# A change to a kernel

A Trainium2 kernel in raw Bass. Each change is traced through the code before it is run; then its result is given, and at the end why.

## The inputs

From the reference program:

~~~python
kernel_name = 'mk_vit_tower_postln_d1_tok_img768_r4_59afe6'
~~~

The reference program's inputs, by name, type and shape:

~~~text
x: float32 [4, 3, 128, 128]
L0_tok_W: float32 [256, 192]
L0_tok_b: float32 [192]
L0_attn_ln_w: float32 [192]
L0_attn_ln_b: float32 [192]
L0_attn_in_proj_w: float32 [768, 192]
L0_attn_conv_w: float32 [384, 1, 4]
L0_attn_conv_b: float32 [384]
L0_attn_x_proj_w: float32 [140, 384]
L0_attn_dt_proj_w: float32 [384, 12]
L0_attn_dt_proj_b: float32 [384]
L0_attn_A_log: float32 [384, 64]
L0_attn_D: float32 [384]
L0_attn_out_proj_w: float32 [192, 384]
L0_ffn_router_w: float32 [64, 192]
L0_ffn_w_gate: float32 [64, 192, 64]
L0_ffn_w_up: float32 [64, 192, 64]
L0_ffn_w_down: float32 [64, 64, 192]
~~~

## The kernel

This version passes the check below. Parts that the changes do not touch are left out, as marked.

~~~python
from contextlib import ExitStack
import concourse.bass as bass
from concourse import mybir
F32 = mybir.dt.float32
BF16 = mybir.dt.bfloat16
I32 = mybir.dt.int32
ALU = mybir.AluOpType
ACT = mybir.ActivationFunctionType
NB = 4
T = 192
TT = 96
E = 192
EK = 96
NC = 3
N = 64
R = 12
CONV = 4
PAIRS = 32
HALF = 32
ROUNDS = 16
PAIR_ROUND = 2
SHIFT = 4
LOOP_END = 9
NEWTON = 3
RSQRT_MAGIC = float(0x5f3759df)
DEG = 8
SUB = 6
RING = 2 * SUB
EPS = 1e-5
def log1p_coefficients():
    import numpy as np
    at = 0.5 + 0.5 * np.cos(np.pi * (np.arange(DEG + 1) + 0.5) / (DEG + 1))
    cheb = np.polynomial.Chebyshev.fit(at, np.log1p(at) / at, DEG, domain=[0, 1])
    return [float(c) for c in cheb.convert(kind=np.polynomial.Polynomial).coef]
DECAY_FIRST = 1
GATE_AFTER = 1
FRONT_STEPS = {
    (9, 0): ["embed"], (10, 1): ["hn_transposed"], (11, 0): ["norm_affine", "in_proj_01"],
    (11, 1): ["take_xz", "in_proj_2"], (12, 0): ["take_z"], (12, 1): ["conv_tanh"], (13, 0): ["x_proj_dt"],
    (13, 1): ["take_dtr", "dt_proj"], (14, 0): ["soft_exp", "x_proj_bc"], (15, 0): ["keep_bc"]}
TAIL_STEPS = {
    (1, 0): ["out_proj"], (2, 0): ["h1_transposed"], (2, 1): ["take_h1T", "router"],
    (3, 0): ["router_exp", "weights_transposed"], (3, 1): ["keep_rw"]}
KEEP_AFTER = (2, 1)
NO_STEPS = {}
VECTOR_FRONT = {
    (10, 0, 0): ["take_h"], (10, 0, 1): ["front_stats"], (10, 0, 2): ["front_mean"], (10, 1, 0): ["front_rsqrt"],
    (10, 1, 1): ["front_norm"], (12, 0, 1): ["conv_0"], (12, 0, 2): ["conv_1"], (12, 1, 0): ["conv_2"],
    (12, 1, 1): ["conv_3"], (12, 1, 2): ["gate"], (13, 0, 1): ["silu_conv"], (14, 0, 2): ["take_v"],
    (14, 1, 0): ["log1p_a"], (14, 1, 1): ["log1p_b"], (14, 1, 2): ["split_b_head"], (15, 0, 0): ["split_b_rest"],
    (15, 0, 1): ["split_c_head"], (15, 0, 2): ["split_c_rest"], (15, 1, 1): ["log1p_c"]}
FRONT_STEPS_1 = {
    (1, 0): ["embed"], (3, 0): ["hn_transposed"], (3, 1): ["norm_affine"], (4, 0): ["in_proj_01"], (4, 1): ["take_xz"],
    (9, 0): ["in_proj_2"], (9, 1): ["take_z"], (11, 0): ["conv_tanh"], (12, 0): ["x_proj_dt"], (12, 1): ["take_dtr"],
    (13, 0): ["dt_proj"], (13, 1): ["soft_exp"], (14, 0): ["x_proj_bc"], (15, 0): ["keep_bc"]}
VECTOR_FRONT_1 = {
    (2, 0, 0): ["take_h"], (2, 0, 1): ["front_stats"], (2, 0, 2): ["front_mean"], (2, 1, 0): ["front_rsqrt"],
    (2, 1, 1): ["front_norm"], (9, 0, 1): ["conv_0"], (9, 1, 0): ["conv_1"], (9, 1, 2): ["conv_2"],
    (10, 0, 1): ["conv_3"], (10, 1, 1): ["gate"], (11, 1, 1): ["silu_conv"], (14, 0, 0): ["take_v"],
    (14, 0, 2): ["log1p_a"], (14, 1, 1): ["log1p_b"], (14, 1, 2): ["split_b_head"], (15, 0, 0): ["split_b_rest"],
    (15, 0, 1): ["split_c_head"], (15, 0, 2): ["split_c_rest"], (15, 1, 1): ["log1p_c"]}
VECTOR_TAIL = {
    (0, 1, 2): ["take_y"], (1, 1, 1): ["residual"], (1, 1, 2): ["tail_stats"], (2, 0, 0): ["tail_mean"],
    (2, 0, 1): ["tail_rsqrt"], (2, 0, 2): ["tail_norm"], (3, 0, 1): ["top_8"], (3, 0, 2): ["top_8_mask"],
    (3, 1, 0): ["route"], (3, 1, 2): ["split_weights"]}
VECTOR_FINISH = {
    (4, 0, 2): ["take_sum"], (4, 1, 0): ["finish_stats"], (4, 1, 1): ["finish_mean"], (4, 1, 2): ["finish_rsqrt",
    "finish_norm"]}
def vit_mamba_moe(nc, x, tok_w, tok_b, ln_w, ln_b, in_w, conv_w, conv_b, xp_w, dtp_w, dtp_b, a_log, d_skip, out_w,
                  router_w, wgu, wd, ident, eye3, out):
    with ExitStack() as ctx:
        def sb(name, shape, dt=F32):
            return ctx.enter_context(nc.sbuf_tensor(name, shape, dt))
        def bank(name, dt=F32):
            return ctx.enter_context(nc.psum_tensor(name, [128, 512], dt))
        def sem(name):
            return ctx.enter_context(nc.semaphore(name))
# ... lines 78 to 107 left out
        zth = sb("zth", [128, NC, T])
        gate_new = sb("gate_new", [128, NC, T])
        gate = sb("gate", [128, NC, T])
        cacc = sb("cacc", [128, NC, T])
        cth = sb("cth", [128, NC, T])
        xs_new = sb("xs_new", [128, NC, T])
        xs = sb("xs", [128, NC, T])
        dtr = sb("dtr", [R, T])
        vabs = sb("vabs", [128, NC, T])
        vexp = sb("vexp", [128, NC, T])
        vmax = sb("vmax", [128, NC, T])
        poly = sb("poly", [128, NC, T])
        dt = sb("dt", [128, NC, T])
        u = sb("u", [128, NC, T])
        bc_new = sb("bc_new", [96, 4, T], BF16)
        bc_split = sb("bc_split", [96, 8, T], BF16)
        bc_rest = sb("bc_rest", [96, 4, T])
        yt = sb("yt", [128, NC, T])
        yg = sb("yg", [128, NC, T])
        res = sb("res", [TT, 2, E])
        h1n = sb("h1n", [TT, 2, E])
        h1Tn = sb("h1Tn", [EK, 2, T])
        h1 = sb("h1", [TT, 2, E])
        h1T = sb("h1T", [EK, 4, T])
        logit = sb("logit", [TT, 2, 64])
# ... lines 133 to 145 left out
        da = sb("da", [128, RING, 2, T])
# ... lines 147 to 158 left out
        hm = sb("hm", [128, 2, T])
        pF = [bank("pF0"), bank("pF1")]
        pB, pC = bank("pB"), bank("pC")
        pY = ctx.enter_context(nc.psum_tensor("pY", [128, 2, 512], F32))
        pG = bank("pG")
        pM = bank("pM")
        def y_of(c):
            return pY[:, c // 2, (c % 2) * T:(c % 2) * T + T]
        def pair(ap, w=T):
            return ap[:, 0:2 * w].rearrange("p (a t) -> p a t", a=2)
        names = """w_embed w_in_proj w_x_proj w_tail x_in zeros_set pad_set da_reset a_exp a_ready sel_ready embed_done hn_ready hnT_done
            hnT_ready in_done xc_copied z_tanh gate_ready conv_ready conv_tanh xs_ready xp_done dtr_ready bc_ready bc_taken kept dtp_done
            vabs_ready vexp_ready vmax_ready u_ready b_filled c_filled b_copied c_copied dbx_done dbx_pool_done da_ready scan_done
            hc_done y_added y_taken yg_ready op_done h1n_ready h1T_done h1T_ready rt_done logit_ready nmax_ready lexp_ready
            wrep_ready wT_done rwn_ready rw_kept h1T_kept h1_kept sum_taken gu_loaded0 gu_loaded1 gu_loaded2 gu_loaded3 dn_loaded0 dn_loaded1 dn_loaded2 dn_loaded3 gu_done dn_done rw_filled
            rw_copied g_tanh hm1_done hm2_done hm_ready out_ready stored settled
            front_v split_v tail_v finish_v""".split()
        s = {n: sem(n) for n in names}
        WEIGHTS = {"w_embed": [(tokw, tok_w), (tokb, tok_b), (idn, ident), (eye, eye3)],
                   "w_in_proj": [(inw, in_w), (lnw, ln_w), (lnb, ln_b), (convw, conv_w), (convb, conv_b)],
                   "w_x_proj": [(xpw, xp_w), (dtw, dtp_w), (dtb, dtp_b), (alog, a_log)],
                   "w_tail": [(outw, out_w), (rw_w, router_w), (dsk, d_skip)]}
        def weights_wait(engine, b, group):
            if isinstance(b, int) and b == 0:
                engine.wait_ge(s[group], 16 * len(WEIGHTS[group]))
        def load_weights(engine, large):
            for group, loads in WEIGHTS.items():
                for n, (dst, src) in enumerate(loads):
                    if (n == 0) == large:
                        engine.dma_start(dst[tuple(slice(None) for _ in dst.shape)], src).then_inc(s[group], 16)
# ... lines 189 to 191 left out
        class Half:
            def __init__(self, b, i, j, r, scan=True, before=True, moe=True, ahead=True, drain=True, last=False,
                         steps=()):
                self.b, self.i, self.j = b, i, j
# ... lines 196 to 208 left out
                self.bank = pB if j == 1 and not scan else pG
            def at(self, *where):
                return isinstance(self.i, int) and (self.i, self.j) == where
        def stages(engine, half, parts):
            def step(name, b):
                if name in parts:
                    parts[name](b)
            def head(b, scan=True, tail=True, experts="on", front=(NO_STEPS, NO_STEPS)):
                for i in range(SHIFT + 1):
                    for j in range(2):
                        half(Half(b, i, j, i % 2, scan=scan, before=tail if i == 0 else scan,
                                  moe=experts == "on" or (experts == "start" and i == SHIFT),
                                  ahead=experts == "on" or (experts == "start" and i >= SHIFT - 1),
                                  drain=experts == "on",
                                  steps=[(VECTOR_TAIL, b - 1)] * tail + [(VECTOR_FINISH, b - 2)] * (experts == "on") +
                                  [(front[1], b + 1)]))
                        if tail:
                            for name in TAIL_STEPS.get((i, j), ()):
                                step(name, b - 1)
                        for name in front[0].get((i, j), ()):
                            step(name, b + 1)
                        if scan and (i, j) == (KEEP_AFTER if tail else (0, 1)):
                            step("keep", b)
                if tail:
                    step("keep_h1", b - 1)
                if experts == "on":
                    step("store", b - 2)
            def rest(b, moe=True, front=(FRONT_STEPS, VECTOR_FRONT)):
                with engine.Fori(0, (LOOP_END - SHIFT - 1) // 2) as turn:
                    for p in range(2):
                        for j in range(2):
                            half(Half(b, turn * 2 + (SHIFT + 1 + p), j, (SHIFT + 1 + p) % 2, moe=moe, ahead=moe, drain=moe))
                for i in range(LOOP_END, ROUNDS):
                    for j in range(2):
                        half(Half(b, i, j, i % 2, moe=moe, ahead=moe, drain=moe,
                                  last=not front and (i, j) == (ROUNDS - 1, 1),
                                  steps=[(front[1], b + 1)] if front else []))
                        if front:
                            for name in front[0].get((i, j), ()):
                                step(name, b + 1)
                step("flush", b)
                if front:
                    step("dt_u", b + 1)
            def experts_alone(b):
                with engine.Fori(0, ROUNDS // 2 - 1) as turn:
                    for p in range(2):
                        for j in range(2):
                            half(Half(b + 1, turn * 2 + (SHIFT + 1 + p), j, (SHIFT + 1 + p) % 2, scan=False, before=False))
                for j in range(2):
                    half(Half(b + 1, SHIFT + ROUNDS - 1, j, (SHIFT + 1) % 2, scan=False, before=False, ahead=False))
                step("drain", b)
                for names in VECTOR_FINISH.values():
                    for name in names:
                        step(name, b)
                step("store", b)
            for names in list(FRONT_STEPS.values()) + list(VECTOR_FRONT.values()):
                for name in names:
                    step(name, 0)
            step("dt_u", 0)
            step("first", 0)
            head(0, tail=False, experts="off", front=(FRONT_STEPS_1, VECTOR_FRONT_1))
            rest(0, moe=False, front=(FRONT_STEPS_1, VECTOR_FRONT_1))
            head(1, experts="start")
            with engine.Fori(1, NB - 1) as b:
                rest(b)
                head(b + 1)
            rest(NB - 1, front=None)
            head(NB, scan=False)
            experts_alone(NB - 1)
        class Steps:
            def __init__(self, engine, name, per):
                self.engine, self.sem, self.per, self.n = engine, s[name], per, 0
            def begin(self, b):
                self.base, self.n = b * self.per, 0
            def done(self, ins):
                ins.then_inc(self.sem, 1)
                self.n += 1
            def wait(self):
                self.engine.wait_ge(self.sem, self.base + self.n)
            def end(self):
                assert self.n == self.per, (self.n, self.per)
        def split3_head(engine, parts, rest, src, st):
            st.done(engine.tensor_copy(parts[0:96], src))
            st.wait()
            st.done(engine.tensor_tensor(rest[0:96], src, parts[0:96], ALU.subtract))
        def split3_rest(engine, parts, rest, st):
            st.wait()
            st.done(engine.tensor_copy(parts[32:64], rest[32:64]))
            st.done(engine.tensor_copy(parts[64:96], rest[64:96]))
            st.wait()
            return engine.tensor_tensor(parts[64:96], rest[64:96], parts[64:96], ALU.subtract)
        @block.sync
        def _(sp):
            sp.dma_start(xb[:, :, :], x[0]).then_inc(s["x_in"], 16)
            load_weights(sp, True)
            def load_x(b):
                sp.wait_ge(s["embed_done"], b)
                sp.dma_start(xb[:, :, :].rearrange("p k t -> p (k t)"),
                             x.rearrange("b p k t -> p b (k t)")[:, bass.ds(b, 1), :]).then_inc(s["x_in"], 16)
            def load_experts(b):
                with sp.Fori(0, ROUNDS // 2) as turn:
                    for j in range(4):
                        k = turn * 4 + j
                        sp.wait_ge(s["gu_done"], b * PAIRS + (k + 1))
                        sp.dma_start(gu_w[:, j].rearrange("p k g c -> p (k g c)"),
                                     wgu[:, bass.ds(k, 1), :]).then_inc(s[f"gu_loaded{j}"], 16)
                        sp.wait_ge(s["dn_done"], b * PAIRS + (k + 1))
                        sp.dma_start(dn_w[:, j, :], wd[:, bass.ds(k, 1), :]).then_inc(s[f"dn_loaded{j}"], 16)
            load_x(1)
            with sp.Fori(0, NB - 2) as b:
                load_x(b + 2)
                load_experts(b)
            load_experts(NB - 2)
            load_experts(NB - 1)
            sp.wait_ge(s["stored"], 16 * NB)
# ... lines 324 to 364 left out
            def dt_proj(b):
                pe.wait_ge(s["dtr_ready"], b + 1)
                for c in range(NC):
                    o = pF[c // 2][:, (c % 2) * T:(c % 2) * T + T]
                    mm = pe.matmul(o, dtw[:, c * 128:(c + 1) * 128], dtr[:, :], start=True, stop=True)
                mm.then_inc(s["dtp_done"], 1)
# ... lines 371 to 380 left out
            def fill_b(b, i, j, parity):
                pe.wait_ge(s["b_copied"], BC0 + b * PAIRS + i * 2 + j)
                spread(0, i, j, pB, parity).then_inc(s["b_filled"], 1)
            def fill_c(b, i, j, parity):
                pe.wait_ge(s["c_copied"], CC0 + b * PAIRS + i * 2 + j)
                spread(1, i, j, pC, parity).then_inc(s["c_filled"], 1)
# ... lines 387 to 402 left out
            def zero_y(b):
                if not isinstance(b, int) or b > 0:
                    pe.wait_ge(s["y_taken"], b * 3)
                for k in range(2):
                    pe.matmul(pY[:, k, 0:2 * T], zero_w[:, :], zero_x[:, :], start=True, stop=True)
# ... lines 408 to 427 left out
            def down(b, q, j, rq):
                pe.wait_ge(s[f"dn_loaded{rq * 2 + j}"], b * (ROUNDS * 8) + (q - rq) * 8 + 16)
                pe.wait_ge(s["hm_ready"], HM0 + 1 + b * PAIRS + q * 2 + j)
                for t in range(2):
                    mm = pe.matmul(pM[0:TT, t * E:(t + 1) * E], hm[:, j, t * TT:(t + 1) * TT], dn_w[:, rq * 2 + j, :],
                                   start=False, stop=False, skip_group_check=True)
                mm.then_inc(s["dn_done"], 1)
            def zero_moe(b):
                if not isinstance(b, int) or b > 0:
                    pe.wait_ge(s["sum_taken"], b)
                pe.matmul(pM[0:TT, 0:2 * E], zero_w[:, 0:TT], zero_x[:, :], start=True, stop=True)
            def half(h):
                b, i, j = h.b, h.i, h.j
                if j == 0:
                    after = (b, i, 1)
                elif h.at(ROUNDS - 1, 1):
                    after = (b + 1, 0, 0)
                else:
                    after = (b, i + 1, 0)
                if h.next:
                    if h.at(ROUNDS - 1, 1):
                        pe.wait_ge(s["bc_taken"], b + 2)
                    fill_b(*after, after[0] % 2)
                if h.moe and j == 0:
                    if h.scan:
                        pe.wait_ge(s["c_copied"], CC0 + 1 + b * PAIRS + i * 2)
                    else:
                        pe.wait_ge(s["rw_copied"], RC0 + h.mb * ROUNDS + h.q)
                    expert_weights(h.mb, h.q, h.mb % 2)
                if h.scan and h.at(1, 0):
                    zero_y(b)
                if h.before:
                    if isinstance(i, int) and i == 0:
                        add_y(b - 1, ROUNDS - 1, j, 1)
                    else:
                        add_y(b, i - 1, j, 1 - h.r)
                if h.next:
                    if h.moe and j == 0:
                        pe.wait_ge(s["rw_copied"], RC0 + 1 + h.mb * ROUNDS + h.q)
                    fill_c(*after, after[0] % 2)
                alone = not h.scan
                if alone:
                    if j == 0:
                        gate_up(h.mb, h.q, 1, h.rq, h.mb % 2, True)
                    elif h.at(SHIFT - 1, 1):
                        gate_up(h.mb + 1, 0, 0, 0, (h.mb + 1) % 2, True)
                    elif h.ahead:
                        gate_up(h.mb, h.q + 1, 0, 1 - h.rq, h.mb % 2, True)
                if j == 0:
                    if h.drain:
                        if h.at(SHIFT, 0):
                            down(h.mb - 1, ROUNDS - 1, 1, 1)
                        else:
                            down(h.mb, h.q - 1, 1, 1 - h.rq)
                    if h.moe and not alone:
                        gate_up(h.mb, h.q, 1, h.rq, h.mb % 2)
                else:
                    if h.moe:
                        if h.at(SHIFT, 1):
                            zero_moe(h.mb)
                        down(h.mb, h.q, 0, h.rq)
                    if h.ahead and not alone:
                        if h.at(SHIFT - 1, 1):
                            gate_up(h.mb + 1, 0, 0, 0, (h.mb + 1) % 2)
                        else:
                            gate_up(h.mb, h.q + 1, 0, 1 - h.rq, h.mb % 2)
            def first_bc(b):
                pe.wait_ge(s["sel_ready"], 2)
                pe.wait_ge(s["bc_taken"], b + 1)
                fill_b(b, 0, 0, 0)
                fill_c(b, 0, 0, 0)
# ... lines 499 to 529 left out
            def in_proj_01(b):
                in_proj(b, 0)
                in_proj(b, 1)
            def in_proj_2(b):
                in_proj(b, 2)
            def drain(b):
                down(b, ROUNDS - 1, 1, 1)
# ... lines 537 to 543 left out
        def _(act):
            def norm_affine(b):
                weights_wait(act, b, "w_in_proj")
                act.wait_ge(s["hnT_done"], b + 1)
                for k in range(2):
                    act.activation(hnT[:, k, :], pF[1][0:EK, k * T:(k + 1) * T], ACT.Identity,
                                   bias=lnb[:, k:k + 1], scale=lnw[:, k:k + 1]).then_inc(s["hnT_ready"], 1)
# ... lines 551 to 557 left out
            def take_z(b):
                act.wait_ge(s["in_done"], b * 3 + 3)
                act.activation(zth[:, 1:3, :], pair(pF[0]), ACT.Tanh, scale=0.5).then_inc(s["z_tanh"], 1)
            def conv_tanh(b):
                act.wait_ge(s["conv_ready"], b * 3 + 3)
                act.activation(cth[:, :, :], cacc[:, :, :], ACT.Tanh, scale=0.5).then_inc(s["conv_tanh"], 1)
            def take_dtr(b):
                act.wait_ge(s["xp_done"], b * 3 + 1)
                act.activation(dtr[:, :], pF[1][0:R, 0:T], ACT.Copy).then_inc(s["dtr_ready"], 1)
            def soft_exp(b):
                weights_wait(act, b, "w_x_proj")
                act.wait_ge(s["dtp_done"], b + 1)
                for c in range(NC):
                    act.activation(vabs[:, c, :], pF[c // 2][:, (c % 2) * T:(c % 2) * T + T], ACT.Abs,
                                   bias=dtb[:, c:c + 1]).then_inc(s["vabs_ready"], 1)
                act.wait_ge(s["vabs_ready"], b * 3 + 3)
                act.activation(vexp[:, :, :], vabs[:, :, :], ACT.Exp, scale=-1.0).then_inc(s["vexp_ready"], 1)
            def decay(b, i, j, r, c):
                v = b * (ROUNDS * SUB) + i * SUB + (j * 3 + c)
                act.wait_ge(s["scan_done"], 1 + v)
                for e in range(2):
                    act.activation(da[:, r * SUB + j * 3 + c, e, 1:T], dt[:, c, 1:T], ACT.Exp,
                                   scale=aneg[:, c, bass.ds(i * 4 + j * 2 + e, 1)]).then_inc(s["da_ready"], 1)
            def copy_b(b, i, j, r):
                k = b * PAIRS + i * 2 + j
                act.wait_ge(s["b_filled"], 1 + k)
                act.wait_ge(s["dbx_done"], DBX0 + (b * ROUNDS + i - 2) * (SUB - 1) + (3, 5)[j])
                if j == 1:
                    act.wait_ge(s["dbx_pool_done"], PD0 + b * ROUNDS + i - 1)
                act.activation(bbc[:, r * 2 + j, :, :], pair(pB), ACT.Copy).then_inc(s["b_copied"], 1)
            def copy_c(b, i, j, r):
                k = b * PAIRS + i * 2 + j
                act.wait_ge(s["c_filled"], 1 + k)
                act.wait_ge(s["hc_done"], 3 + k * 3)
                act.activation(cbc[:, r * 2 + j, :, :], pair(pC), ACT.Copy).then_inc(s["c_copied"], 1)
            def copy_weights(b, q, rq):
                act.wait_ge(s["rw_filled"], b * ROUNDS + q + 1)
                act.wait_ge(s["hm_ready"], b * PAIRS + q * 2)
                act.activation(rwb[:, rq * 2:rq * 2 + 2, :], pair(pC), ACT.Copy).then_inc(s["rw_copied"], 1)
            def gate_tanh(b, k, j, bank_):
                act.wait_ge(s["gu_done"], GU0 + 1 + b * PAIRS + k)
                act.activation(gth[:, j, :], bank_[:, 0:T], ACT.Tanh, scale=0.5).then_inc(s["g_tanh"], 1)
            def half(h):
                if h.scan and h.at(0, 0):
                    act.wait_ge(s["u_ready"], h.b + 1)
                    for c in range(NC):
                        decay(h.b, 0, 0, 0, c)
                ahead = []
                if h.scan and h.j == 0:
                    ahead = [(h.b, h.i, 1, h.r, c) for c in range(NC)]
                elif h.scan and not h.at(ROUNDS - 1, 1):
                    ahead = [(h.b, h.i + 1, 0, 1 - h.r, c) for c in range(NC)]
                for unit in ahead[:DECAY_FIRST]:
                    decay(*unit)
                if h.moe:
                    if h.j == 0:
                        copy_weights(h.mb, h.q, h.rq)
                    gate_tanh(h.mb, h.k, h.j, h.bank)
                for unit in ahead[DECAY_FIRST:]:
                    decay(*unit)
                if h.next:
                    if h.j == 0:
                        copy_bc(h.b, h.i, 1, h.r)
                    elif h.at(ROUNDS - 1, 1):
                        copy_bc(h.b + 1, 0, 0, 0)
                    else:
                        copy_bc(h.b, h.i + 1, 0, 1 - h.r)
            def copy_bc(b, i, j, r):
                copy_b(b, i, j, r)
                copy_c(b, i, j, r)
            def first_a(b):
                act.activation(alog[:, :, :], alog[:, :, :], ACT.Exp).then_inc(s["a_exp"], 1)
                act.wait_ge(s["a_exp"], 1)
                act.mul(aneg[:, :, :], alog[:, :, :], -1.0).then_inc(s["a_ready"], 1)
                act.wait_ge(s["a_ready"], 1)
                act.wait_ge(s["da_reset"], 1)
                copy_bc(0, 0, 0, 0)
            def keep(b):
                act.wait_ge(s["u_ready"], b + 1)
                if not isinstance(b, int) or b > 0:
                    act.wait_ge(s["yg_ready"], b)
                    act.wait_ge(s["h1n_ready"], b * 2)
                for new, old in ((xs_new, xs), (gate_new, gate), (h_new, h)):
                    act.activation(old[:, :, :], new[:, :, :], ACT.Copy).then_inc(s["kept"], 1)
            def keep_bc(b):
                act.wait_ge(s["bc_ready"], b * 2 + 2)
                if not isinstance(b, int) or b > 1:
                    act.wait_ge(s["c_filled"], (b - 1) * PAIRS)
                act.activation(bc_split[:, bass.ds((b % 2) * 4, 4), :], bc_new[:, :, :], ACT.Copy).then_inc(s["bc_taken"], 1)
            def keep_rw(b):
                act.wait_ge(s["rwn_ready"], b + 1)
                if not isinstance(b, int) or b > 1:
                    act.wait_ge(s["rw_filled"], (b - 1) * ROUNDS)
                act.activation(rw_split[:, bass.ds((b % 2) * 2, 2), :], rw_new[:, :, :], ACT.Copy).then_inc(s["rw_kept"], 1)
            def keep_h1(b):
                act.wait_ge(s["h1n_ready"], b * 2 + 2)
                if not isinstance(b, int) or b > 0:
                    act.wait_ge(s["sum_taken"], b)
                act.activation(h1[:, :, :], h1n[:, :, :], ACT.Copy).then_inc(s["h1_kept"], 1)
            def take_h1T(b):
                act.wait_ge(s["h1T_done"], b + 1)
                act.activation(h1Tn[:, :, :], pair(pF[1][0:EK, :]), ACT.Copy).then_inc(s["h1T_ready"], 1)
                if not isinstance(b, int) or b > 1:
                    act.wait_ge(s["gu_done"], GU0 + (b - 1) * PAIRS)
                act.activation(h1T[:, bass.ds((b % 2) * 2, 2), :], pair(pF[1][0:EK, :]), ACT.Copy).then_inc(s["h1T_kept"], 1)
            def router_exp(b):
                act.wait_ge(s["logit_ready"], b + 1)
                act.wait_ge(s["nmax_ready"], b + 1)
                for t in range(2):
                    act.activation(lexp[:, t, :], logit[:, t, :], ACT.Exp,
                                   bias=nmax[:, t:t + 1]).then_inc(s["lexp_ready"], 1)
            def store(b):
                act.wait_ge(s["out_ready"], b * 2 + 2)
                act.dma_start(out_v[:, bass.ds(b * 2, 2), :], outb[:, :, :]).then_inc(s["stored"], 16)
            parts = {"first": first_a, "norm_affine": norm_affine, "take_xz": take_xz, "take_z": take_z, "conv_tanh": conv_tanh,
                     "take_dtr": take_dtr, "soft_exp": soft_exp, "keep_bc": keep_bc, "keep": keep, "take_h1T": take_h1T,
                     "router_exp": router_exp, "keep_rw": keep_rw, "keep_h1": keep_h1, "store": store}
            load_weights(act, False)
            stages(act, half, parts)
        @block.vector
        def _(dve):
            NORM = 2 * 2 + 3 + 3 * NEWTON
            f = Steps(dve, "front_v", NORM + 1 + 9 + 1 + 1 + DEG + 1)
            g = Steps(dve, "split_v", 8)
            w = Steps(dve, "tail_v", 1 + NORM + 2 + 2 + 1 + 2 + 1 + 4)
            e = Steps(dve, "finish_v", NORM)
            def settle():
                dve.sem_inc(s["settled"], 1)
            def norm_stats(kind, src, st):
                st.wait()
                for t in range(2):
                    st.done(dve.bn_stats(stats[kind][:, t, :], src[:, t, :]))
            def norm_mean(kind, st):
                st.wait()
                settle()
                for t in range(2):
                    st.done(dve.bn_aggr(mv[kind][:, t, :], stats[kind][:, t, :]))
                st.wait()
                st.done(dve.tensor_scalar(var[kind][:, :], mv[kind][:, :, 1], EPS, None, ALU.add))
            def norm_rsqrt(kind, st):
                r, nw, v = rstd[kind], newton[kind], var[kind]
                st.wait()
                st.done(dve.tensor_single_scalar(r[:, :].bitcast(I32), v[:, :].bitcast(I32), 1, ALU.logical_shift_right))
                st.wait()
                st.done(dve.tensor_scalar(r[:, :].bitcast(I32), r[:, :].bitcast(I32), -1.0, RSQRT_MAGIC, ALU.mult, ALU.add))
                for _ in range(NEWTON):
                    st.wait()
                    st.done(dve.tensor_tensor(nw[:, :], r[:, :], r[:, :], ALU.mult))
                    st.wait()
                    st.done(dve.scalar_tensor_tensor(nw[:, :], nw[:, :], -0.5, v[:, :], ALU.mult, ALU.mult))
                    st.wait()
                    st.done(dve.scalar_tensor_tensor(r[:, :], nw[:, :], 1.5, r[:, :], ALU.add, ALU.mult))
            def norm_apply(kind, src, dst, st, ready):
                st.wait()
                for t in range(2):
                    dve.tensor_scalar(dst[:, t, :], src[:, t, :], mv[kind][:, t, 0:1], rstd[kind][:, t:t + 1],
                                      ALU.subtract, ALU.mult).then_inc(s[ready], 1)
            def front_stats(b):
                norm_stats("front", h_new, f)
            def front_mean(b):
                norm_mean("front", f)
            def front_rsqrt(b):
                norm_rsqrt("front", f)
            def front_norm(b):
                norm_apply("front", h_new, hn, f, "hn_ready")
            def tail_stats(b):
                norm_stats("tail", res, w)
            def tail_mean(b):
                norm_mean("tail", w)
            def tail_rsqrt(b):
                norm_rsqrt("tail", w)
            def tail_norm(b):
                if not isinstance(b, int) or b > 0:
                    dve.wait_ge(s["h1_kept"], b)
                norm_apply("tail", res, h1n, w, "h1n_ready")
            def finish_mean(b):
                norm_mean("finish", e)
            def finish_rsqrt(b):
                norm_rsqrt("finish", e)
            def finish_norm(b):
                if not isinstance(b, int) or b > 0:
                    dve.wait_ge(s["stored"], b * 16)
                norm_apply("finish", ores, outb, e, "out_ready")
                e.end()
# ... lines 742 to 748 left out
            def take_gate(b):
                dve.wait_ge(s["z_tanh"], b * 2 + 1)
                dve.scalar_tensor_tensor(gate_new[:, 0, :], zth[:, 0, :], 1.0, pF[1][:, T:2 * T], ALU.add,
                                         ALU.mult).then_inc(s["gate_ready"], 1)
                dve.wait_ge(s["z_tanh"], b * 2 + 2)
                for c in (1, 2):
                    dve.scalar_tensor_tensor(gate_new[:, c, :], zth[:, c, :], 1.0, pF[0][:, (c - 1) * T:c * T], ALU.add,
                                             ALU.mult).then_inc(s["gate_ready"], 1)
            def conv(b, k):
                if k == 0:
# ... lines 759 to 761 left out
                else:
                    f.wait()
                for c in range(NC):
                    tap, wk = xpad[:, c, k:k + T], convw[:, c, k:k + 1]
# ... lines 766 to 769 left out
                    else:
                        dve.scalar_tensor_tensor(cacc[:, c, :], tap, wk, cacc[:, c, :], ALU.mult,
                                                 ALU.add).then_inc(s["conv_ready"], 1)
            def silu_conv(b):
                dve.wait_ge(s["conv_tanh"], b + 1)
                f.done(dve.tensor_scalar(cth[:, :, :], cth[:, :, :], 0.5, 0.5, ALU.mult, ALU.add))
                f.wait()
                dve.tensor_tensor(xs_new[:, :, :], cth[:, :, :], cacc[:, :, :], ALU.mult).then_inc(s["xs_ready"], 1)
            def take_v(b):
                weights_wait(dve, b, "w_x_proj")
                dve.wait_ge(s["vabs_ready"], b * 3 + 3)
                for c in range(NC):
                    dve.tensor_scalar(vmax[:, c, :], pF[c // 2][:, (c % 2) * T:(c % 2) * T + T],
                                      dtb[:, c:c + 1], 0.0, ALU.add, ALU.max).then_inc(s["vmax_ready"], 1)
            def log1p(b, part):
                if part == 0:
                    dve.wait_ge(s["vexp_ready"], b + 1)
                    f.done(dve.tensor_scalar(poly[:, :, :], vexp[:, :, :], LOG1P_Q[-1], None, ALU.mult))
                for k in list(range(DEG - 1, -1, -1))[(0, 2, 5)[part]:(2, 5, 8)[part]]:
                    f.wait()
                    f.done(dve.scalar_tensor_tensor(poly[:, :, :], poly[:, :, :], LOG1P_Q[k], vexp[:, :, :], ALU.add,
                                                    ALU.mult))
            def split_head(b, q):
                if q == 0:
                    g.begin(b)
                    if not isinstance(b, int) or b > 0:
                        dve.wait_ge(s["bc_taken"], b)
                dve.wait_ge(s["xp_done"], b * 3 + 2 + q)
                split3_head(dve, bc_new[:, 2 * q:2 * q + 2], bc_rest[:, 2 * q:2 * q + 2], pair(pF[q][0:96, :]), g)
            def split_rest(b, q):
                split3_rest(dve, bc_new[:, 2 * q:2 * q + 2], bc_rest[:, 2 * q:2 * q + 2], g).then_inc(s["bc_ready"], 1)
            def flush(b):
                recur(b, ROUNDS - 1, 1, NC - 1, 1)
            def dt_u(b):
                f.wait()
                dve.wait_ge(s["vmax_ready"], b * 3 + 3)
                if not isinstance(b, int) or b > 0:
                    dve.wait_ge(s["da_ready"], b * (ROUNDS * SUB * 2))
                    dve.wait_ge(s["dbx_done"], DBX0 + b * (ROUNDS * (SUB - 1)))
                    dve.wait_ge(s["dbx_pool_done"], PD0 + b * ROUNDS)
                f.done(dve.tensor_tensor(dt[:, :, :], poly[:, :, :], vmax[:, :, :], ALU.add))
                f.wait()
                dve.tensor_tensor(u[:, :, :], dt[:, :, :], xs_new[:, :, :], ALU.mult).then_inc(s["u_ready"], 1)
                f.end()
            def products(b, i, j, c, r):
                m = j * 3 + c
                v = b * (ROUNDS * SUB) + i * SUB + m
                slot = r * 2 + j
                if c == 0:
                    dve.wait_ge(s["b_copied"], BC0 + 1 + b * PAIRS + i * 2 + j)
                dve.wait_ge(s["scan_done"], SCAN0 - 1 + v)
                dve.tensor_tensor(pair(dbx[:, m % 2, :]), u[:, c:c + 1, :].to_broadcast([128, 2, T]), bbc[:, slot],
                                  ALU.mult).then_inc(s["dbx_done"], 1)
            def recur(b, i, j, c, r):
                m = j * 3 + c
                v = b * (ROUNDS * SUB) + i * SUB + m
                if m == SUB - 1:
                    product, at = dbx_pool, r
                    dve.wait_ge(s["dbx_pool_done"], PD0 + 1 + b * ROUNDS + i)
                else:
                    product, at = dbx, m % 2
                    dve.wait_ge(s["dbx_done"], DBX0 + 1 + (b * ROUNDS + i) * (SUB - 1) + m)
                dve.wait_ge(s["da_ready"], 2 + v * 2)
                dve.wait_ge(s["hc_done"], 1 + v)
                dve.tensor_tensor_scan(hs[:, r * SUB + m].rearrange("p a t -> p (a t)"),
                                       da[:, r * SUB + m].rearrange("p a t -> p (a t)"),
                                       product[:, at, :], 0.0, ALU.mult, ALU.add).then_inc(s["scan_done"], 1)
            def gate_product(b, k, j, bank_):
                dve.wait_ge(s["g_tanh"], 1 + b * PAIRS + k)
                dve.scalar_tensor_tensor(hm1[:, j, :], gth[:, j, :], 1.0, bank_[:, 0:T], ALU.add,
                                         ALU.mult).then_inc(s["hm1_done"], 1)
                dve.wait_ge(s["hm1_done"], 1 + b * PAIRS + k)
                dve.wait_ge(s["hm_ready"], HM0 - 1 + b * PAIRS + k)
                dve.tensor_tensor(hm2[:, j, :], hm1[:, j, :], bank_[:, 256:256 + T], ALU.mult).then_inc(s["hm2_done"], 1)
            def between(h, c):
                for table, image in h.steps:
                    for name in table.get((h.i, h.j, c), ()):
                        parts[name](image)
            def half(h):
                b, i, j = h.b, h.i, h.j
                if h.scan:
                    if h.at(0, 0):
                        dve.wait_ge(s["u_ready"], b + 1)
                    for c in range(NC):
                        if (j, c) != (1, NC - 1):
                            products(b, i, j, c, h.r)
                        if c > 0:
                            recur(b, i, j, c - 1, h.r)
                        elif j == 1:
                            recur(b, i, 0, NC - 1, h.r)
                        elif not h.at(0, 0):
                            recur(b, i - 1, 1, NC - 1, 1 - h.r)
                        if c == GATE_AFTER and h.moe:
                            gate_product(h.mb, h.k, j, h.bank)
                        between(h, c)
                else:
                    gate_product(h.mb, h.k, j, h.bank)
                    for c in range(NC):
                        between(h, c)
            def take_y(b):
                w.begin(b)
                weights_wait(dve, b, "w_tail")
                dve.wait_ge(s["y_added"], YA0 + (b + 1) * (ROUNDS * SUB))
                dve.wait_ge(s["kept"], b * 3 + 3)
                for c in range(NC):
# ... lines 875 to 877 left out
                dve.scalar_tensor_tensor(yg[:, :, :], yt[:, :, :], 0.5, gate[:, :, :], ALU.mult,
                                         ALU.mult).then_inc(s["yg_ready"], 1)
            def residual(b):
                dve.wait_ge(s["op_done"], b + 1)
                w.done(dve.scalar_tensor_tensor(res[:, :, :], h[:, :, :], 2.0, pair(pF[0][0:TT, :]), ALU.mult, ALU.add))
            def top_8(b):
# ... lines 884 to 888 left out
                for t in range(2):
                    w.done(dve.max(top8[:, t, :], logit[:, t, :]))
                w.wait()
                dve.tensor_scalar(nmax[:, :], top8[:, :, 0], -1.0, None, ALU.mult).then_inc(s["nmax_ready"], 1)
            def top_8_mask(b):
                for t in range(2):
                    w.done(dve.match_replace(lrest[:, t, :], top8[:, t, :], logit[:, t, :], -3.0e38))
                w.wait()
                w.done(dve.tensor_tensor(lmask[:, :, :], lrest[:, :, :], logit[:, :, :], ALU.not_equal))
            def route(b):
                w.wait()
                dve.wait_ge(s["lexp_ready"], b * 2 + 2)
                for t in range(2):
                    w.done(dve.scalar_tensor_tensor(lmask[:, t, :], lmask[:, t, :], 1.0, lexp[:, t, :], ALU.mult, ALU.mult,
                                                    accum_out=wsum[:, t:t + 1]))
                w.wait()
                w.done(dve.reciprocal(winv[:, :], wsum[:, :]))
                w.wait()
                for t in range(2):
                    dve.tensor_scalar(wrep[:, t],
                                      lmask[:, t, :].rearrange("p (a o e) -> p a o e", a=2, o=1).to_broadcast([TT, 2, 3, HALF]),
                                      winv[:, t:t + 1], 0.5, ALU.mult, ALU.mult).then_inc(s["wrep_ready"], 1)
            def split_weights(b):
                dve.wait_ge(s["wT_done"], b + 1)
# ... lines 913 to 917 left out
            def take_sum(b):
                dve.wait_ge(s["dn_done"], DN0 + (b + 1) * PAIRS)
                dve.wait_ge(s["h1_kept"], b + 1)
                dve.tensor_tensor(ores[:, :, :], h1[:, :, :], pair(pM[0:TT, :]), ALU.add).then_inc(s["sum_taken"], 1)
            def finish_stats(b):
                e.begin(b)
                dve.wait_ge(s["sum_taken"], b + 1)
                for t in range(2):
                    e.done(dve.bn_stats(stats["finish"][:, t, :], ores[:, t, :]))
            dve.memset(zero_w[:, :], 0.0)
            dve.memset(zero_x[:, :], 0.0).then_inc(s["zeros_set"], 1)
            dve.memset(xpad[:, :, 0:CONV - 1], 0.0).then_inc(s["pad_set"], 1)
            dve.memset(da[:, :, :, 0:1], 0.0).then_inc(s["da_reset"], 1)
            dve.wait_ge(s["w_embed"], 16 * len(WEIGHTS["w_embed"]))
            for sel, copies in ((sel_state, 128), (sel_expert, 64)):
                dve.tensor_copy(sel[:, :, :], eye[:, :].rearrange("p (a o) -> p a o", o=1).to_broadcast([96, HALF, copies])
                                ).then_inc(s["sel_ready"], 1)
            parts = {"take_h": take_h, "front_stats": front_stats, "front_mean": front_mean, "front_rsqrt": front_rsqrt,
                     "front_norm": front_norm, "gate": take_gate,
                     "conv_0": lambda b: conv(b, 0), "conv_1": lambda b: conv(b, 1), "conv_2": lambda b: conv(b, 2),
                     "conv_3": lambda b: conv(b, 3), "silu_conv": silu_conv, "take_v": take_v,
                     "log1p_a": lambda b: log1p(b, 0), "log1p_b": lambda b: log1p(b, 1), "log1p_c": lambda b: log1p(b, 2),
                     "split_b_head": lambda b: split_head(b, 0), "split_b_rest": lambda b: split_rest(b, 0),
                     "split_c_head": lambda b: split_head(b, 1), "split_c_rest": lambda b: split_rest(b, 1),
                     "flush": flush, "dt_u": dt_u, "take_y": take_y, "residual": residual, "tail_stats": tail_stats,
                     "tail_mean": tail_mean, "tail_rsqrt": tail_rsqrt, "tail_norm": tail_norm, "top_8": top_8,
                     "top_8_mask": top_8_mask, "route": route, "split_weights": split_weights, "take_sum": take_sum,
                     "finish_stats": finish_stats, "finish_mean": finish_mean, "finish_rsqrt": finish_rsqrt,
                     "finish_norm": finish_norm}
            stages(dve, half, parts)
        @block.gpsimd
        def _(pool):
            for name, n in (("dbx_done", DBX0), ("dbx_pool_done", PD0), ("scan_done", SCAN0), ("hc_done", HC0), ("y_added", YA0),
                            ("b_copied", BC0), ("c_copied", CC0), ("rw_copied", RC0), ("gu_done", GU0), ("dn_done", DN0),
                            ("hm2_done", HM20), ("hm_ready", HM0)):
                pool.sem_inc(s[name], n)
            def weigh(b, k, j, rq):
                pool.wait_ge(s["rw_copied"], RC0 + 1 + b * ROUNDS + (k - j) // 2)
                pool.wait_ge(s["hm2_done"], HM20 + 1 + b * PAIRS + k)
                pool.wait_ge(s["dn_done"], DN0 - 1 + b * PAIRS + k)
                pool.tensor_tensor(hm[:, j, :], hm2[:, j, :], rwb[:, rq * 2 + j, :], ALU.mult).then_inc(s["hm_ready"], 1)
            def half(h):
                b, i, j = h.b, h.i, h.j
                if h.scan and j == 1:
                    v = b * (ROUNDS * SUB) + i * SUB
                    pool.wait_ge(s["u_ready"], b + 1)
                    pool.wait_ge(s["b_copied"], BC0 + 1 + b * PAIRS + i * 2 + 1)
                    pool.wait_ge(s["scan_done"], SCAN0 - SUB + v)
                    pool.tensor_tensor(pair(dbx_pool[:, h.r, :]), u[:, NC - 1:NC, :].to_broadcast([128, 2, T]),
                                       bbc[:, h.r * 2 + 1], ALU.mult).then_inc(s["dbx_pool_done"], 1)
                if h.scan:
                    pool.wait_ge(s["c_copied"], CC0 + 1 + b * PAIRS + i * 2 + j)
                    for c in range(NC):
                        m = h.r * SUB + j * 3 + c
                        v = b * (ROUNDS * SUB) + i * SUB + (j * 3 + c)
                        pool.wait_ge(s["scan_done"], SCAN0 + 1 + v)
                        pool.wait_ge(s["y_added"], 1 + v)
                        pool.tensor_tensor(hc[:, m], hs[:, m], cbc[:, h.r * 2 + j], ALU.mult).then_inc(s["hc_done"], 1)
                if h.moe:
                    weigh(h.mb, h.k, j, h.rq)
            stages(pool, half, {})
LOG1P_Q = log1p_coefficients()
def kernel(**inputs):
# ... lines 981 to 986 left out
    def chunks(w, n):
        return w.reshape(n, w.shape[0] // n, *w.shape[1:]).swapaxes(0, 1)
# ... lines 989 to 992 left out
    arrays = {
# ... lines 994 to 1011 left out
        "eye3": np.tile(np.eye(HALF, dtype=np.float32), (3, 1)),
# ... lines 1013 to 1015 left out
    aps = {k: nc.dram_tensor(k, v.shape, mb.dt.from_np(v.dtype), kind="ExternalInput").ap() for k, v in arrays.items()}
    out = nc.dram_tensor("out", (NB, T, E), F32, kind="ExternalOutput").ap()
# ... lines 1018 to 1021 left out
~~~

## The check

Each version is built for the chip and then run in the instruction-level simulator with its race detector on. The run must end, and the outputs must be finite and agree with the reference within bounds. A version can fail by a data race, a semaphore race, a deadlock, NaN or inf, wrong values, a read of memory that it has not written, or a refusal by the build. The simulator fills memory that was never written with NaN and refuses most reads of bytes that still belong to an earlier tile.

## Change 1, to the kernel above

~~~diff
--- before.py
+++ after.py
@@ -48,7 +48,7 @@
     (10, 1, 1): ["front_norm"], (12, 0, 1): ["conv_0"], (12, 0, 2): ["conv_1"], (12, 1, 0): ["conv_2"],
     (12, 1, 1): ["conv_3"], (12, 1, 2): ["gate"], (13, 0, 1): ["silu_conv"], (14, 0, 2): ["take_v"],
     (14, 1, 0): ["log1p_a"], (14, 1, 1): ["log1p_b"], (14, 1, 2): ["split_b_head"], (15, 0, 0): ["split_b_rest"],
-    (15, 0, 1): ["split_c_head"], (15, 0, 2): ["split_c_rest"], (15, 1, 1): ["log1p_c"]}
+    (15, 0, 1): ["split_c_head"], (15, 0, 2): ["split_c_rest"], (15, 1, 0): ["log1p_c"], (15, 1, 1): ["take_dt"]}
 FRONT_STEPS_1 = {
     (1, 0): ["embed"], (3, 0): ["hn_transposed"], (3, 1): ["norm_affine"], (4, 0): ["in_proj_01"], (4, 1): ["take_xz"],
     (9, 0): ["in_proj_2"], (9, 1): ["take_z"], (11, 0): ["conv_tanh"], (12, 0): ["x_proj_dt"], (12, 1): ["take_dtr"],
@@ -58,7 +58,7 @@
     (2, 1, 1): ["front_norm"], (9, 0, 1): ["conv_0"], (9, 1, 0): ["conv_1"], (9, 1, 2): ["conv_2"],
     (10, 0, 1): ["conv_3"], (10, 1, 1): ["gate"], (11, 1, 1): ["silu_conv"], (14, 0, 0): ["take_v"],
     (14, 0, 2): ["log1p_a"], (14, 1, 1): ["log1p_b"], (14, 1, 2): ["split_b_head"], (15, 0, 0): ["split_b_rest"],
-    (15, 0, 1): ["split_c_head"], (15, 0, 2): ["split_c_rest"], (15, 1, 1): ["log1p_c"]}
+    (15, 0, 1): ["split_c_head"], (15, 0, 2): ["split_c_rest"], (15, 1, 0): ["log1p_c"], (15, 1, 1): ["take_dt"]}
 VECTOR_TAIL = {
     (0, 1, 2): ["take_y"], (1, 1, 1): ["residual"], (1, 1, 2): ["tail_stats"], (2, 0, 0): ["tail_mean"],
     (2, 0, 1): ["tail_rsqrt"], (2, 0, 2): ["tail_norm"], (3, 0, 1): ["top_8"], (3, 0, 2): ["top_8_mask"],
@@ -117,7 +117,7 @@
         vexp = sb("vexp", [128, NC, T])
         vmax = sb("vmax", [128, NC, T])
         poly = sb("poly", [128, NC, T])
-        dt = sb("dt", [128, NC, T])
+        dt = sb("dt", [128, 2 * NC, T])
         u = sb("u", [128, NC, T])
         bc_new = sb("bc_new", [96, 4, T], BF16)
         bc_split = sb("bc_split", [96, 8, T], BF16)
@@ -168,7 +168,7 @@
             return ap[:, 0:2 * w].rearrange("p (a t) -> p a t", a=2)
         names = """w_embed w_in_proj w_x_proj w_tail x_in zeros_set pad_set da_reset a_exp a_ready sel_ready embed_done hn_ready hnT_done
             hnT_ready in_done xc_copied z_tanh gate_ready conv_ready conv_tanh xs_ready xp_done dtr_ready bc_ready bc_taken kept dtp_done
-            vabs_ready vexp_ready vmax_ready u_ready b_filled c_filled b_copied c_copied dbx_done dbx_pool_done da_ready scan_done
+            vabs_ready vexp_ready vmax_ready dt_ready u_ready b_filled c_filled b_copied c_copied dbx_done dbx_pool_done da_ready scan_done
             hc_done y_added y_taken yg_ready op_done h1n_ready h1T_done h1T_ready rt_done logit_ready nmax_ready lexp_ready
             wrep_ready wT_done rwn_ready rw_kept h1T_kept h1_kept sum_taken gu_loaded0 gu_loaded1 gu_loaded2 gu_loaded3 dn_loaded0 dn_loaded1 dn_loaded2 dn_loaded3 gu_done dn_done rw_filled
             rw_copied g_tanh hm1_done hm2_done hm_ready out_ready stored settled
@@ -248,7 +248,7 @@
                                 step(name, b + 1)
                 step("flush", b)
                 if front:
-                    step("dt_u", b + 1)
+                    step("take_u", b + 1)
             def experts_alone(b):
                 with engine.Fori(0, ROUNDS // 2 - 1) as turn:
                     for p in range(2):
@@ -264,7 +264,7 @@
             for names in list(FRONT_STEPS.values()) + list(VECTOR_FRONT.values()):
                 for name in names:
                     step(name, 0)
-            step("dt_u", 0)
+            step("take_u", 0)
             step("first", 0)
             head(0, tail=False, experts="off", front=(FRONT_STEPS_1, VECTOR_FRONT_1))
             rest(0, moe=False, front=(FRONT_STEPS_1, VECTOR_FRONT_1))
@@ -575,8 +575,9 @@
             def decay(b, i, j, r, c):
                 v = b * (ROUNDS * SUB) + i * SUB + (j * 3 + c)
                 act.wait_ge(s["scan_done"], 1 + v)
+                of_chunk = dt[:, bass.ds((b % 2) * NC + c, 1), 1:T].rearrange("p a t -> p (a t)")
                 for e in range(2):
-                    act.activation(da[:, r * SUB + j * 3 + c, e, 1:T], dt[:, c, 1:T], ACT.Exp,
+                    act.activation(da[:, r * SUB + j * 3 + c, e, 1:T], of_chunk, ACT.Exp,
                                    scale=aneg[:, c, bass.ds(i * 4 + j * 2 + e, 1)]).then_inc(s["da_ready"], 1)
             def copy_b(b, i, j, r):
                 k = b * PAIRS + i * 2 + j
@@ -598,14 +599,13 @@
                 act.wait_ge(s["gu_done"], GU0 + 1 + b * PAIRS + k)
                 act.activation(gth[:, j, :], bank_[:, 0:T], ACT.Tanh, scale=0.5).then_inc(s["g_tanh"], 1)
             def half(h):
-                if h.scan and h.at(0, 0):
-                    act.wait_ge(s["u_ready"], h.b + 1)
-                    for c in range(NC):
-                        decay(h.b, 0, 0, 0, c)
                 ahead = []
                 if h.scan and h.j == 0:
                     ahead = [(h.b, h.i, 1, h.r, c) for c in range(NC)]
-                elif h.scan and not h.at(ROUNDS - 1, 1):
+                elif h.next and h.at(ROUNDS - 1, 1):
+                    act.wait_ge(s["dt_ready"], h.b + 2)
+                    ahead = [(h.b + 1, 0, 0, 0, c) for c in range(NC)]
+                elif h.next:
                     ahead = [(h.b, h.i + 1, 0, 1 - h.r, c) for c in range(NC)]
                 for unit in ahead[:DECAY_FIRST]:
                     decay(*unit)
@@ -632,6 +632,9 @@
                 act.wait_ge(s["a_ready"], 1)
                 act.wait_ge(s["da_reset"], 1)
                 copy_bc(0, 0, 0, 0)
+                act.wait_ge(s["dt_ready"], 1)
+                for c in range(NC):
+                    decay(0, 0, 0, 0, c)
             def keep(b):
                 act.wait_ge(s["u_ready"], b + 1)
                 if not isinstance(b, int) or b > 0:
@@ -677,7 +680,7 @@
         @block.vector
         def _(dve):
             NORM = 2 * 2 + 3 + 3 * NEWTON
-            f = Steps(dve, "front_v", NORM + 1 + 9 + 1 + 1 + DEG + 1)
+            f = Steps(dve, "front_v", NORM + 1 + 9 + 1 + 1 + DEG)
             g = Steps(dve, "split_v", 8)
             w = Steps(dve, "tail_v", 1 + NORM + 2 + 2 + 1 + 2 + 1 + 4)
             e = Steps(dve, "finish_v", NORM)
@@ -800,17 +803,21 @@
                 split3_rest(dve, bc_new[:, 2 * q:2 * q + 2], bc_rest[:, 2 * q:2 * q + 2], g).then_inc(s["bc_ready"], 1)
             def flush(b):
                 recur(b, ROUNDS - 1, 1, NC - 1, 1)
-            def dt_u(b):
+            def take_dt(b):
                 f.wait()
                 dve.wait_ge(s["vmax_ready"], b * 3 + 3)
+                if not isinstance(b, int) or b > 1:
+                    dve.wait_ge(s["da_ready"], (b - 1) * (ROUNDS * SUB * 2))
+                dve.tensor_tensor(dt[:, bass.ds((b % 2) * NC, NC), :], poly[:, :, :], vmax[:, :, :],
+                                  ALU.add).then_inc(s["dt_ready"], 1)
+                f.end()
+            def take_u(b):
+                dve.wait_ge(s["dt_ready"], b + 1)
                 if not isinstance(b, int) or b > 0:
-                    dve.wait_ge(s["da_ready"], b * (ROUNDS * SUB * 2))
                     dve.wait_ge(s["dbx_done"], DBX0 + b * (ROUNDS * (SUB - 1)))
                     dve.wait_ge(s["dbx_pool_done"], PD0 + b * ROUNDS)
-                f.done(dve.tensor_tensor(dt[:, :, :], poly[:, :, :], vmax[:, :, :], ALU.add))
-                f.wait()
-                dve.tensor_tensor(u[:, :, :], dt[:, :, :], xs_new[:, :, :], ALU.mult).then_inc(s["u_ready"], 1)
-                f.end()
+                dve.tensor_tensor(u[:, :, :], dt[:, bass.ds((b % 2) * NC, NC), :], xs_new[:, :, :],
+                                  ALU.mult).then_inc(s["u_ready"], 1)
             def products(b, i, j, c, r):
                 m = j * 3 + c
                 v = b * (ROUNDS * SUB) + i * SUB + m
@@ -939,7 +946,7 @@
                      "log1p_a": lambda b: log1p(b, 0), "log1p_b": lambda b: log1p(b, 1), "log1p_c": lambda b: log1p(b, 2),
                      "split_b_head": lambda b: split_head(b, 0), "split_b_rest": lambda b: split_rest(b, 0),
                      "split_c_head": lambda b: split_head(b, 1), "split_c_rest": lambda b: split_rest(b, 1),
-                     "flush": flush, "dt_u": dt_u, "take_y": take_y, "residual": residual, "tail_stats": tail_stats,
+                     "flush": flush, "take_dt": take_dt, "take_u": take_u, "take_y": take_y, "residual": residual, "tail_stats": tail_stats,
                      "tail_mean": tail_mean, "tail_rsqrt": tail_rsqrt, "tail_norm": tail_norm, "top_8": top_8,
                      "top_8_mask": top_8_mask, "route": route, "split_weights": split_weights, "take_sum": take_sum,
                      "finish_stats": finish_stats, "finish_mean": finish_mean, "finish_rsqrt": finish_rsqrt,
~~~

### Trace

1. The hunks, in order.
- `VECTOR_FRONT` and `VECTOR_FRONT_1`: `log1p_c` moves from (15,1,1) to (15,1,0); a new `take_dt` stands at (15,1,1).
- `dt` grows from 3 to 6 chunks of T: 3*192*4 = 2304 bytes per partition more.
- New semaphore `dt_ready`.
- `rest` and the prologue call `take_u` in place of `dt_u`.
- ACT `decay`: reads `dt` at chunk `(b % 2) * NC + c`.
- ACT `half`: the block of three decays at (0,0), with its wait on `u_ready`, is removed. At (15,1) a wait on `dt_ready` is added and `ahead` becomes three decays of image b+1. Other j = 1 halves test `h.next`.
- ACT `first_a`: gains a `dt_ready` wait and three decays.
- DVE: `f` loses one step; `dt_u` is split into `take_dt` and `take_u`; `parts` is renamed to match.

2. Step counts of `f`. `dt_u` did one `f.done` (the add) and called `f.end()`. `take_dt` increments `dt_ready` instead, so one step is lost, and the constant loses its last `+ 1`. The log1p part gives 1 + DEG = 9 steps, matching `+ 1 + DEG` at the end. The total agrees. `take_u` uses no `f`, so an `f.end()` in `take_dt` leaves no later step. Closed by `f = Steps(dve, "front_v", NORM + 1 + 9 + 1 + 1 + DEG)`.

3. Prologue. DVE runs the names of `VECTOR_FRONT` in dict order: `log1p_c`, `take_dt` (`dt_ready` becomes 1), then `take_u` waits `dt_ready >= 1`, giving `u_ready` = 1. ACT runs `first_a`: `copy_bc(0,0,0,0)`, then `dt_ready >= 1`, then `decay(0, 0, 0, 0, c)`. Its waits are `scan_done >= 1 + v`, for v = 0..2. These rest on Pool's `sem_inc` of SCAN0, whose value is in a left-out line; the original decays at (0,0) made the same waits. `dt` chunks 0..2 are written by `take_dt(0)` before the read. In the old order the decays came before `copy_bc` in neither case, since `first` precedes `head(0)`; `copy_bc` needs nothing from the decays. The prologue runs through.

4. Reuse of the two halves of `dt`. `take_dt(2)` rewrites chunks 0..2, last read by the decays of image 0. Its wait is `da_ready >= (2 - 1) * 192`, and image 0 makes 16*6*2 = 192 increments, so all its reads have ended. `take_dt(3)` waits 384, which covers image 1. `take_dt(1)` needs no wait, as chunks 3..5 are fresh. The other reader, `take_u`, is on DVE; `take_u(b-2)` comes a whole image before, with the recurrence and the waits of `u_ready` between. Closed for overwriting.

5. Reuse of `da` by the early decays. At (15,1) of image 0, `decay(1, 0, 0, 0, c)` has v = 96 + c and waits `scan_done >= 97 + c`. The slot is 0*SUB + c, last scanned at i = 14 (r = 0), m = c, scan number 84 + c, the (85 + c)th. The distance is 12 = RING scans, the same distance as every other decay's: for (1,0) into slot r=1, v = 6 uses the same formula. No new overwriting of `da`, and `recur` still counts `da_ready` with `2 + v * 2`, ACT increments remaining in v order.

6. Operand legality. `dt[:, bass.ds(..., 1), 1:T].rearrange("p a t -> p (a t)")` is [128, 191] with unit step at an fp32 address; partitions come from dim 0. The merge joins a size-1 dim, so no strides conflict. ACT reading SBUF fp32 is legal. Whether the builder accepts merging such a view is not printed, and no finding rests on it.

7. The (15,1) half of image 0. `rest(0, moe=False, ...)`. ACT reaches `act.wait_ge(s["dt_ready"], 2)`. Can DVE post it? DVE at c = 0: `products(0,15,1,0)` needs `b_copied` for (15,1), posted by ACT in half (15,0). `recur(0,15,0,2)` needs decays made in (14,1). Then `between` runs `log1p_c`. At c = 1: `products`, then `recur(0,15,1,0)`, whose `da` was made by ACT in (15,0); its `hc_done` comes from Pool, needing `c_copied` of earlier halves. `h.moe` is false, so no `gate_product`. `between(h, 1)` runs `take_dt(1)` and `dt_ready` becomes 2. ACT goes on. Image 0 passes.

8. The same half with experts on: image 1, the first trip of `with engine.Fori(1, NB - 1) as b: rest(b)`. `moe` is True and `at(15, 1)` holds because i is a Python int. ACT's `half` in order:
- `elif h.next and h.at(ROUNDS - 1, 1): act.wait_ge(s["dt_ready"], h.b + 2)`, here 3, while building `ahead`;
- one decay (`ahead[:DECAY_FIRST]`);
- only then `gate_tanh(h.mb, h.k, h.j, h.bank)`, which increments `g_tanh`.

The definition of `h.next` is left out, but PE and ACT both handle (15,1) inside `if h.next`, preparing image b+1, and image 1 has a successor, so it is true here.

9. DVE in that half. At c = 1, after `recur`:
`if c == GATE_AFTER and h.moe: gate_product(h.mb, h.k, j, h.bank)` with GATE_AFTER = 1, then `between(h, c)`, which runs `take_dt`. So `gate_product` precedes `take_dt` in the one stream. It starts with `dve.wait_ge(s["g_tanh"], 1 + b * PAIRS + k)`, with the same `h.mb` and `h.k` that ACT uses.

10. Could an earlier `gate_tanh` already have met it? `head(1, experts="start")` has moe only at i = 4: two halves. `rest(1)` has i = 5..15: 22 halves, so (15,1) is the 24th. ACT has made 23 increments before it. With q = 11, k = 23 and mb = 0 (the fields are set in left-out lines; the counting of halves gives the same), the wait is for 24. The 24th is the one standing behind the `dt_ready` wait.

11. Could `dt_ready` reach 3 another way? Its only increment is in `take_dt`, once per image: 0 in the prologue, 1 in `rest(0)`, 2 at (15,1,1) of image 1. That third one stands behind `gate_product`. Thus ACT waits for DVE's `take_dt`, and DVE waits for ACT's `gate_tanh`. Both waits are in program order on their own queues, so neither engine can pass. Before the change `dt_u` was behind `flush` and ACT waited for `u_ready` only in the next image's (0,0), after this `gate_tanh`.

12. Remaining places. `take_u` waits `dt_ready >= b + 1`, `dbx_done` and `dbx_pool_done`, so `u` is protected as before; dropping the `da_ready` wait there is right, since `u` is not read by the decays. `keep` still waits `u_ready`. For the last image `last` is set and `front=None`, so no `dt_ready` is awaited if `next` excludes it. These add no fault.

13. Weighing. Image 0 and `head(1)` run through; at (15,1) of image 1 a cycle between ACT and DVE closes on every schedule, with no timing to avoid it. No race or wrong value was found ahead of it. The forecast is that the run never ends and stops as a deadlock; the remaining doubt is the builder's treatment of the merged `dt` view.

Verdict before the run: it deadlocks (chance of passing: 3 in 100).

### Result

The version deadlocked.

~~~text
DeadlockException: Deadlock detected!
simulate(): machine quiescent with 22 timeline(s) still parked — deadlock:
  Core 0: DVE waits for ACT, ACT waits for DVE.
  The program has branches, so an instruction said to be still to come may never run.
  Core 0: DVE is stuck at I-9746 (TensorScalarPtr, kernel.py:846): g_tanh (Sem172) is 23 and must be >= 24. ACT I-5172 (Activation, kernel.py:600) adds 1 on each pass of its loop, and ACT is stuck in that loop at I-13682; 61 more instructions would add to it.
  Core 0: ACT is stuck at I-13682 (FusedRegOps, just before kernel.py:580): dt_ready (Sem131) is 2 and must be >= 3. DVE I-9759 (TensorTensor, kernel.py:811) would add 1, but comes 7 instructions after I-9746, where DVE is stuck.
  Core 0: SP is stuck at I-13407 (FusedRegOps, just before kernel.py:316): dn_done (Sem169) is 27 and must be >= 28. PE I-1408 (Matmult, kernel.py:432) adds 1 on each pass of its loop, and PE is stuck in that loop at I-2480; 62 more instructions would a
~~~

## Trying a fix

Steps 8 to 11 found it: DVE's `g_tanh` wait, 23 of 24, precedes `take_dt`; ACT's `dt_ready` wait, 2 of 3, precedes `gate_tanh`. A repair must post `dt_ready` before `gate_product`. The table suffices, keeping ACT's early decays; `VECTOR_FRONT_1` runs without experts. The SP line is cut.

~~~diff
--- before.py
+++ after.py
@@ -49,5 +49,5 @@
     (12, 1, 1): ["conv_3"], (12, 1, 2): ["gate"], (13, 0, 1): ["silu_conv"], (14, 0, 2): ["take_v"],
     (14, 1, 0): ["log1p_a"], (14, 1, 1): ["log1p_b"], (14, 1, 2): ["split_b_head"], (15, 0, 0): ["split_b_rest"],
-    (15, 0, 1): ["split_c_head"], (15, 0, 2): ["split_c_rest"], (15, 1, 0): ["log1p_c"], (15, 1, 1): ["take_dt"]}
+    (15, 0, 1): ["split_c_head"], (15, 0, 2): ["split_c_rest"], (15, 1, 0): ["log1p_c", "take_dt"]}
 FRONT_STEPS_1 = {
     (1, 0): ["embed"], (3, 0): ["hn_transposed"], (3, 1): ["norm_affine"], (4, 0): ["in_proj_01"], (4, 1): ["take_xz"],
~~~

`take_dt` now runs at c = 0, needing only earlier `da_ready` counts and DVE's own polynomial and maximum. The scan before it uses decays from ACT's previous halves. ACT can then pass its wait and post the 24th `g_tanh`. Step counts and stored bytes stay unchanged. The remaining risk is a fault in images 2 and 3 hidden by the stop, likely tied to the left-out definition of `h.next`; the printed reuse waits make that small. Chance of passing: 90 in 100.

The patched version passed the check.

The run confirms that posting `dt_ready` at c = 0 cures the cycle and that images 2 and 3 finish; it was not run on a chip. The early decays and both halves of `dt` stay. Only the issue order on DVE changes: in half (15, 1), `take_dt` now comes ahead of the c = 1 product, scan and `gate_product`. "A repair must post `dt_ready` before `gate_product`" is too strong: ACT's wait and decays could instead move behind `gate_tanh`.

## Why change 1 failed

The rule is the code's: two in-order streams each wait for an increment that lies behind the other's wait, so no schedule can end it. The Trainium skill's page "Debugging Trainium Hangs" lists unsatisfiable semaphore waits as a cause of hangs, so a chip would hang too (not run).

The trace in hindsight. Steps 8 to 11 decided it, and they hold. Steps 8 and 10 rested on left-out fields (`h.next`, `h.mb`, `h.q`, `h.k`); the message bears them out for this half. Step 5's distance of 12 scans follows from the printed indices, but that a wait for `97 + c` covers the scan before it needs SCAN0, whose value is not printed; the patched version keeps that wait and passed with the race detector on.

The doubt in steps 6 and 13 about the merged `dt` view was settled by the first run, which the build let through. The overwriting claims of step 4 for images 2 and 3, and step 12's account of the last image, were reached only by the patched version, and its pass agrees with them. No second fault showed.

To carry over. When a wait is added or moved earlier in one engine's stream, list the increments that it now precedes on that engine, and check that the increment waited for does not need one of them first, directly or through other engines. Do this in an image where the optional work (`moe`) is on, since the first image may skip the cycle.
